# A change to a kernel

A Trainium2 kernel in raw Bass. Each change is traced through the code before it is run; then its result is given, and at the end why.

## The inputs

From the reference program:

~~~python
kernel_name = 'mk_xattn_ffn_d4_seqx_r8_94c0ba'
~~~

The reference program's inputs, by name, type and shape:

~~~text
x: float32 [32, 64, 128]
ctx_1024: float32 [32, 64, 128]
L0_xattn_ln1_g: float32 [128]
L0_xattn_ln1_b: float32 [128]
L0_xattn_ln2_g: float32 [128]
L0_xattn_ln2_b: float32 [128]
L0_xattn_Wq: float32 [128, 1024]
L0_xattn_Wkv: float32 [128, 2048]
L0_xattn_Wo: float32 [1024, 128]
L0_ffn_ln_gamma: float32 [128]
L0_ffn_ln_beta: float32 [128]
L0_ffn_fc1_q: int32 [128, 512]
L0_ffn_fc1_scales: float32 [1, 512]
L0_ffn_fc1_bias: float32 [512]
L0_ffn_fc2_q: int32 [512, 128]
L0_ffn_fc2_scales: float32 [4, 128]
L0_ffn_fc2_bias: float32 [128]
L1_xattn_Wq: float32 [128, 128]
L1_xattn_bq: float32 [128]
L1_xattn_Wk: float32 [128, 128]
L1_xattn_bk: float32 [128]
L1_xattn_Wv: float32 [128, 128]
L1_xattn_bv: float32 [128]
L1_xattn_Wo: float32 [128, 128]
L1_xattn_bo: float32 [128]
L1_ffn_w_r1: float32 [128, 32]
L1_ffn_b_r1: float32 [32]
L1_ffn_w_r2: float32 [32, 8]
L1_ffn_b_r2: float32 [8]
L1_ffn_w_h1: float32 [128, 32]
L1_ffn_b_h1: float32 [32]
L1_ffn_w_h2: float32 [32, 1]
L1_ffn_b_h2: float32 [1]
L1_ffn_expert_w1: float32 [8, 256, 64]
L1_ffn_expert_b1: float32 [8, 64]
L1_ffn_expert_w2: float32 [8, 64, 384]
L1_ffn_expert_b2: float32 [8, 384]
L1_ffn_w_s1: float32 [256, 64]
L1_ffn_b_s1: float32 [64]
L1_ffn_w_s2: float32 [64, 384]
L1_ffn_b_s2: float32 [384]
L1_ffn_shared_weight: float32 []
L1_ffn_w_f1: float32 [128, 256]
L1_ffn_b_f1: float32 [256]
L1_ffn_w_f2: float32 [256, 128]
L1_ffn_b_f2: float32 [128]
L1_ffn_integration_weight: float32 [128]
L1_ffn_mu: float32 [128]
L2_xattn_Wq: float32 [128, 128]
L2_xattn_bq: float32 [128]
L2_xattn_Wk: float32 [128, 128]
L2_xattn_bk: float32 [128]
L2_xattn_Wv: float32 [128, 128]
L2_xattn_bv: float32 [128]
L2_xattn_Wo: float32 [128, 128]
L2_xattn_bo: float32 [128]
L2_ffn_W_in: float32 [128, 512]
L2_ffn_b_in: float32 [512]
L2_ffn_W_out: float32 [512, 128]
L2_ffn_b_out: float32 [128]
L3_xattn_Wq: float32 [128, 128]
L3_xattn_bq: float32 [128]
L3_xattn_Wk: float32 [128, 128]
L3_xattn_bk: float32 [128]
L3_xattn_Wv: float32 [128, 128]
L3_xattn_bv: float32 [128]
L3_xattn_Wo: float32 [128, 128]
L3_xattn_bo: float32 [128]
L3_ffn_gate_w: float32 [8, 128]
L3_ffn_weight: float32 [8, 128, 128]
~~~

## The kernel

This version passes the check below. Parts that the changes do not touch are left out, as marked.

~~~python
from contextlib import ExitStack
import numpy as np
import concourse.bass as bass
from concourse import mybir
F32 = mybir.dt.float32
BF16 = mybir.dt.bfloat16
I32 = mybir.dt.int32
U32 = mybir.dt.uint32
ALU = mybir.AluOpType
ACT = mybir.ActivationFunctionType
AX = mybir.AxisListType
B, S, D = 32, 64, 128
P = 128
TILES = B * S // P
BANKS = 8
# ... lines 16 to 19 left out
DH2 = D // H2
# ... lines 21 to 51 left out
        for fills, job, n, k in jobs:
# ... lines 53 to 57 left out
        self.at, self.banks, self.per_pair = {}, banks or {}, None
    def bank(self, job, t):
        b = self.banks[job]
        return b[t.n] if isinstance(b, dict) else b[t.n % 2]
    def before(self, job, t, more=0):
# ... lines 63 to 68 left out
    at, n = {}, 0
    for name, width in parts:
        at[name] = (n, width)
# ... lines 72 to 94 left out
def build(nc, A, out, stop=99):
    banks = Banks()
    ctx = ExitStack()
    with ctx:
        def sb(name, shape, dt=F32):
            return ctx.enter_context(nc.sbuf_tensor(name, shape, dt))
# ... lines 101 to 107 left out
        cT = sb("cT", [P, B * S])
# ... lines 109 to 120 left out
        def col(table, at, name, i=0, n=1):
# ... lines 122 to 136 left out
        twiceb = sb("twiceb", [P, P], BF16)
        m1b = sb("m1b", [P, P], BF16)
        m23b = sb("m23b", [P, 2, 512], BF16)
# ... lines 140 to 175 left out
        psum = ctx.enter_context(nc.psum_tensor("psum", [P, BANKS, 512], F32))
        def ps(k, n=512, m=0):
            return psum[:, k, m:m + n]
        full = [sem(f"bank_full{k}") for k in range(BANKS)]
        free = [sem(f"bank_free{k}") for k in range(BANKS)]
        def fill(pe, plan, job, t):
            pe.wait_ge(free[plan.bank(job, t)], plan.before(job, t, 1))
# ... lines 183 to 193 left out
        LOADS = [("w0qk0", *half_qk(0)), ("x_tok", x_tok[:, 0:EARLY], A["x_tok"][:, 0:EARLY]), ("ident", const[:, 0:P], A["const"][:, 0:P]),
# ... lines 195 to 197 left out
                 ("w0q", w0q[:, :, :], A["w0q"]), ("cT", cT[:, :], A["cT"]), ("wa", wa[:, :], A["wa"]),
# ... lines 199 to 207 left out
        def sp_load_be2(sp):
# ... lines 209 to 212 left out
            sel = A["const"][0:E, slice(CONST["sel"][0], CONST["sel"][0] + EC * P)].rearrange("e (c h k) -> e c h k", c=EC, h=2)
# ... lines 214 to 221 left out
        def sp_load_w1f(sp):
            def put(name, src, rows=slice(0, P), a=0, width=None):
# ... lines 224 to 235 left out
            low, high = slice(0, HE), slice(HE, P)
# ... lines 237 to 302 left out
        def act_setup_rest(act):
            nc.scalar.activation(dv("tanh"), vec("shared"), ACT.Tanh, scale=0.5).then_inc(sw_tanh, 1)
            for n, scale in enumerate((D ** -0.5, DH2 ** -0.5, DH2 ** -0.5)):
# ... lines 306 to 309 left out
        def dve_setup(dve):
            have(dve, "const")
            nc.vector.tensor_copy(identb[:, :], ident)
            for r in (slice(0, S), slice(S, P)):
                nc.vector.tensor_copy(twiceb[r, :].rearrange("p (b k) -> p b k", b=2), ident[r, r].unsqueeze(1).to_broadcast((S, 2, S)))
            nc.vector.tensor_copy(m1b[:, :], mat(const, CONST, "m1"))
            for n in range(2):
                m = nc.vector.tensor_copy(m23b[:, n, :].rearrange("p (h k) -> p h k", k=S),
# ... lines 318 to 411 left out
        class Tail:
            def __init__(self, plan, bias, double=False, affine=None, ready=None, job="lnt", norm=None):
# ... lines 414 to 496 left out
        FRONT_BANKS = {"h": 5, "qk": 4, "s0a": 0, "s0b": 1, "s1a": 2, "s1b": 3, "s": 5, "v": 7, "fo": 6, "out": 4, "q0": 5, "q1": 6, "q2": 7, "pt": 4,
                       "t0a": 0, "t0b": 1, "key": 5, "lat": 7, "lnt": 6, "u0a": 4, "u0b": 5, "att": 1, "l1": 6, "t1a": 2, "t1b": 3, "q3": 0,
# ... lines 499 to 501 left out
        FRONT_PE = [("h", 8), ("qk", 9), ("score", 4), ("as", 9), ("fo", 8), ("out", 5), ("queries", 3), ("pt", 9), ("turn0", 4), ("key", 3),
                    ("lat", 2), ("lnt", 7), ("u0", 4), ("att", 9), ("l1", 8), ("turn1", 4), ("q3", 3), ("l2", 10), ("u1", 4), ("ou", 9)]
        FRONT_ACT = [("h", 8), ("qk", 9), ("exp0", 4), ("e1", 9), ("exp1", 4), ("pt", 9), ("turn0", 4), ("key", 3), ("lat", 2), ("lnt", 7),
                     ("u0", 4), ("l1", 8), ("turn1", 4), ("l2", 10), ("u1", 4)]
        FRONT_DVE = [("add2", 10), ("max0", 4), ("silu", 8), ("max1", 4), ("as", 9), ("own", 0), ("ctx", 1), ("add1", 8), ("again", 6), ("inv0", 4),
                     ("p", 9), ("add0", 5), ("inv1", 4), ("queries", 3), ("apply", 0), ("apply2", 10), ("turn0", 4), ("apply1", 8), ("ctx apply", 1),
                     ("att", 9), ("apply0", 5), ("again apply", 6), ("turn1", 4), ("q3", 3)]
        FRONT_POOL = [("root2", 10), ("own", 0), ("ctx", 1), ("root1", 8), ("again", 6), ("probs0", 4), ("root0", 5), ("probs1", 4), ("bias0", 6),
# ... lines 510 to 555 left out
        def wgt(n, w):
            return mat(wa, WA, f"a{n}{w}")
# ... lines 558 to 594 left out
        def front_pe(pe, kind, n_tile):
# ... lines 596 to 605 left out
            if kind == "qk":
                k = a0.bank("qk", t)
                if t.n == 0:
                    have(pe, "wa", "cT")
                    pe.wait_ge(consts_ready, 1)
                fill(pe, a0, "qk", t)
                nc.tensor.matmul(ps(k, P, P), wgt(1, "k"), cols(cT, t), start=True, stop=True)
                lnT_of(pe, tail_f0, t)
                nc.tensor.matmul(ps(k, P), wgt(1, "q"), cols(lnT, t), start=True, stop=True).then_inc(full[k], 1)
# ... lines 615 to 628 left out
            if kind == "as":
# ... lines 630 to 632 left out
                stored(pe, a0, "qk", t)
# ... lines 634 to 636 left out
                nc.tensor.matmul(ps(k, P), cols(cT, t), wgt(1, "v"), start=True, stop=True).then_inc(full[k], 1)
# ... lines 638 to 686 left out
            if kind == "lnt":
# ... lines 688 to 709 left out
            if kind == "ou":
# ... lines 711 to 713 left out
                nc.tensor.matmul(ps(k, D), y1[u], wgt(1, "o"), start=True, stop=True).then_inc(full[k], 1)
# ... lines 715 to 725 left out
        def front_act(act, kind, n_tile):
# ... lines 727 to 739 left out
            if kind == "qk":
                u, k = a1_slot(t), a0.bank("qk", t)
                if t.n == 0:
                    act.wait_ge(bqs_ready, 3)
                filled(act, a0, "qk", t)
# ... lines 745 to 777 left out
            if kind == "lnt":
# ... lines 779 to 814 left out
        def largest(dve, t, b):
            filled(dve, a0, f"s{b}a", t)
            filled(dve, a0, f"s{b}b", t)
            nc.vector.tensor_reduce(negmax0[:, b, :], psum[:, 2 * b:2 * b + 2, :].rearrange("p a (g k) -> p (a g) k", g=4),
# ... lines 819 to 824 left out
        def front_dve(dve, kind, n_tile):
# ... lines 826 to 843 left out
            if kind == "own":
# ... lines 845 to 899 left out
        def probs(pool, t, b):
            pool.wait_ge(a0_rsum, t.times(2, b + 1))
            for half in range(2):
                g = slice(4 * half, 4 * half + 4)
                pool.tensor_tensor(p0[:, b, g, :], e0[:, b, g, :], rsum0[:, b, g].unsqueeze(2).to_broadcast((P, 4, P)),
                                   ALU.mult).then_inc(a0_probs, 1)
        def front_pool(pool, kind, n_tile):
# ... lines 907 to 909 left out
            if kind == "own":
# ... lines 911 to 960 left out
        def front_dve_run(dve):
            for step in range(FULL_STEPS):
# ... lines 963 to 965 left out
                if step == FIRST_SCORES:
                    first = ("own", "ctx", "max0", "max1", "inv0", "queries")
# ... lines 968 to 983 left out
        SIDE = {"A": slice(0, HE), "B": slice(HE, P)}
        def turns():
            return [((0, 0), None, 1, None), ((1, 0), (0, 0), None, None), ((0, 1), (1, 0), None, None), ((1, 1), (0, 1), 2, None),
                    ((2, 0), (1, 1), 3, 0), ((3, 0), (2, 0), None, 1), ((2, 1), (3, 0), None, None), ((3, 1), (2, 1), None, None)]
        def pe_turn(new, old, routed, ended):
            def at(kind, arg=None):
                return [(kind, *new, arg)]
            def of(kind):
                return [(kind, *old, None)] if old else []
            first = [] if new[0] or new[1] else [("R", 0, 0, None)]
            order = first + (at("O") if new[1] == 0 and new[0] else []) + at("H", 0) + at("H", 1)
            order += [("L", 0, 0, None)] + at("H", 2) + at("H", 3) + at("H", "s") + [("R", 1, 0, None)] + at("O") if first else []
            if new[1] == 0:
                order += at("M", "A0") + at("M", "B0")
                order += (at("H", 2) if not first else []) + at("M", "A1") + (at("H", 3) if not first else []) + at("M", "B1")
                order += (at("H", "s") if not first else []) + at("M", "A2") + at("M", "B2") + at("M", "AB")
            else:
                order += at("H", 2) + at("H", 3) + at("H", "s")
            order += of("F") + ([("L" if first else "R", routed, 0, None)] if routed else []) + at("B", BETA) + at("X", BETA)
            order += [("L", routed, 0, None)] if routed and not first else []
            order += [("Z", ended, 1, None)] if ended is not None else []
            if new[1] == 0:
                order += of("ha") + of("G") + at("W") + at("B", GATE) + at("X", GATE)
            else:
                order += at("B", GATE) + at("X", GATE) + of("ha") + of("G") + at("B", ALPHA) + at("X", ALPHA)
            return order
        def scaled_by_act(c, it):
            return it != c % 2 and (c, it) != (N1 - 2, 1)
        def act_turn(new, old, routed, ended):
            def at(kind, arg=None):
                return [(kind, *new, arg)]
            def of(kind):
                return [(kind, *old, None)] if old else []
            first = [] if new[0] or new[1] else [("R", 0, 0, None)]
            if new[1] == 0:
                order = first + (at("O") if new[0] else []) + at("H", 0) + at("H", 1) + at("M", "A0") + at("M", "B0") + at("H", 2) + at("M", "A1")
                order += at("H", 3) + at("M", "B1") + at("H", "s") + at("M", "A2") + at("M", "B2") + at("M", "AB")
            else:
                order = at("H", 0) + at("H", 1) + at("H", 2) + at("H", 3) + at("H", "s")
            order += of("F") + ([("R", routed, 0, None)] if routed and not first else []) + at("C", BETA)
            routing = [("K", routed, 0, None)] if routed and not first else []
            if new[1] == 0:
                order += of("ha") + at("D") + at("W") + routing + at("C", GATE)
            else:
                order += at("D") + routing + at("C", GATE) + of("ha") + (of("G") if scaled_by_act(*old) else []) + at("C", ALPHA)
            return order
        def dve_turn(new, old, routed, ended):
            def at(kind, arg=None):
                return [(kind, *new, arg)]
            def of(kind):
                return [(kind, *old, None)] if old else []
            first = [] if new[0] or new[1] else [("L", 0, 0, None), ("K", 0, 0, None)]
            order = first
            for m in MASKS:
                order = order + at("M", m)
            if old and old[1] == 0:
                order += of("V")
            order += [("L", 1, 0, None), ("K", 1, 0, None)] if first else []
            order += at("err") + at("clamp") + ([("L", routed, 0, None)] if routed and not first else [])
            routing = [("K", routed, 0, None)] if routed and not first else []
            if new[1] == 0:
                order += of("G") + ([("Z", ended, 1, None)] if ended is not None else []) + at("S") + routing + at("U") + at("E")
            else:
                order += at("S") + routing + of("G") + at("U") + at("E") + at("P")
            return order
        LAST, PREV = N1 - 1, N1 - 2
        def of_last(kind, arg=None):
            return (kind, LAST, 1, arg)
        def of_prev(kind):
            return (kind, PREV, 1, None)
        PE_END = [of_last("B", BETA), of_last("X", BETA), ("lnt0", 0), ("lnt0", 1), of_last("B", GATE), of_last("X", GATE),
                  ("lnt0", 2), ("lnt0", 3), of_last("B", ALPHA), of_last("X", ALPHA), of_prev("ha"), of_prev("G"), ("qk", 0), ("qk", 1),
                  ("s", 0), ("v", 0), of_last("F"), ("v", 1), of_last("ha"), ("s", 1), ("qk", 2), of_last("G"), ("lnt0", 4), of_prev("Z"),
                  ("t", 0), ("qk", 3), of_last("Z")]
        ACT_END = [of_last("C", BETA), ("lnt0", 0), ("lnt0", 1), of_last("D"), ("lnt0", 2), ("lnt0", 3), of_last("C", GATE),
                   of_last("C", ALPHA), of_prev("ha"), ("qk", 0), ("qk", 1), ("v", 0), of_last("F"), ("v", 1), of_last("ha"), ("exp table", 0),
                   ("qk", 2), ("s", 0), ("lnt0", 4), ("t", 0), ("qk", 3), ("s", 1)]
        DVE_END = [of_last("err"), ("own", 0), ("own", 1), ("apply", 0), ("apply", 1), ("own", 2), ("own", 3), of_last("clamp"), ("apply", 2),
                   ("apply", 3), ("own", 4), of_last("S"), ("apply", 4), of_last("U"), of_last("E"), of_last("P"), ("max", 0), ("s", 0), of_prev("G"),
                   ("max", 1), ("s", 1), ("own", 5), of_prev("Z"), of_last("G"), ("apply", 5), of_last("Z")]
        POOL_END = [("root", 0), ("root", 1), ("own", 0), ("own", 1), ("root", 2), ("root", 3), ("own", 2), ("own", 3), ("root", 4), ("own", 4), ("km", 0), ("km", 1),
                    ("km", 2), ("root", 5), ("own", 5), ("km", 3)]
# ... lines 1066 to 1072 stand in the diff
        ATT_LAST = 9
        DRAIN_PE = [("lnt", 11), ("K", 0), ("av", 14), ("ot", 13), ("v", 15), ("t", 15), ("out", 13), ("lnt", 12), ("ot", 14), ("av", 15), ("out", 14),
                    ("ot", 15), ("out", 15), ("lnt", 13), ("K", 1), ("lnt", 14), ("V", 0), ("lnt", 15)]
        DRAIN_ACT = [("lnt", 11), ("ot", 13), ("v", 15), ("t", 15), ("ot", 14), ("Kh", 0), ("lnt", 12), ("Kh", 1), ("ot", 15), ("Kh", 2), ("lnt", 13),
                     ("Kh", 3), ("lnt", 14), ("Kh", 4), ("lnt", 15)]
        DRAIN_DVE = [("tail", 12), ("rsum", 14), ("av", 14), ("add", 13), ("stats", 13), ("largest", 0), ("rsum", 15), ("av", 15), ("add", 14),
                     ("stats", 14), ("tail", 13), ("add", 15), ("stats", 15), ("tail", 14), ("largest", 1), ("tail", 15), ("largest", 2)]
        DRAIN_BANKS = {("K", 0): 7, ("av", 14): 1, ("ot", 13): 3, ("out", 13): 3, ("lnt", 12): 0, ("ot", 14): 6, ("out", 14): 6, ("av", 15): 2, ("K", 1): 1,
                       ("ot", 15): 3, ("lnt", 13): 0, ("out", 15): 3, ("V", 0): 5, ("lnt", 14): 0, ("lnt", 15): 0}
        def drained(order, drain):
            rest = [x for x in drain if x[0] not in ("K", "V", "Kh", "largest")]
            at = order.index(rest[0])
            assert sorted(order[at:]) == sorted(rest), (order[at:], rest)
            return order[:at] + drain
        def att_steps(order, done=()):
            return [x for step in range(TILES + ATT_LAST) for x in ((kind, step - lag) for kind, lag in order)
                    if 0 <= x[1] < TILES and x not in done]
        def att_plain(order):
            return att_steps([(kind, lag) for kind, lag in order if kind not in ("lnt0", "own", "apply", "root")])
        def att_outputs(kind):
            return {"s": ["s0", "s1", "s2", "s3"], "t": ["t1", "t0"]}.get(kind, [kind])
        def outputs(x):
            kind, c, it, arg = x
            if kind == "H":
                return [f"h{it}{arg}"]
            if kind == "M":
                return [f"m{it}{arg}"]
            if kind == "B":
                return [f"c{it}A{arg}", f"c{it}B{arg}"]
            if kind == "X":
                return [f"c{it}s{p}" for p in shared_parts(it, arg)]
            return {"R": ["rh"], "L": ["lg"], "O": ["oh"], "W": ["cwA", "cwB"], "Z": ["xo"], "F": [f"hh{it}", f"f1{it}0", f"f1{it}1"],
                    "ha": [f"ha{it}"], "G": [f"f2{it}"]}[kind]
        def shared_parts(it, p):
            return {BETA: (BETA, GATE), GATE: (ALPHA,) if it else (), ALPHA: ()}[p]
        def front(kind, n):
            return ("front", kind, n)
        def of_first(kind, arg=None):
            return (kind, 0, 0, arg)
        PE_MIX = [front("qk", 11), front("h", 12), front("as", 11), of_first("R"), front("out", 15), of_first("H", 0), front("lnt", 13),
                  front("fo", 12), of_first("H", 1), front("pt", 11), of_first("L"), of_first("H", 2), front("att", 11), front("h", 13),
                  of_first("H", 3), front("l1", 12), front("ou", 11), of_first("H", "s"), front("l2", 10), front("lnt", 14), ("R", 1, 0, None),
                  front("fo", 13), of_first("O"), front("h", 14), of_first("M", "A0"), of_first("M", "B0"), front("l1", 13),
                  of_first("M", "A1"), of_first("M", "B1"), front("lnt", 15), of_first("M", "A2"), front("l2", 11), of_first("M", "B2"),
                  ("L", 1, 0, None), of_first("M", "AB"), front("fo", 14), front("h", 15), of_first("B", BETA), front("l1", 14),
                  of_first("X", BETA), front("qk", 12), of_first("W"), front("fo", 15), front("as", 12), of_first("B", GATE),
                  of_first("X", GATE), front("l1", 15)]
        ACT_MIX = [front("qk", 11), front("h", 12), front("lnt", 13), front("e1", 11), ("gelu table", 0), of_first("R"), of_first("H", 0),
                   front("pt", 11), of_first("H", 1), of_first("K"), of_first("H", 2), front("h", 13), of_first("H", 3), front("l1", 12),
                   front("l2", 10), front("lnt", 14), of_first("H", "s"), of_first("O"), ("R", 1, 0, None), front("h", 14), of_first("M", "A0"), of_first("M", "B0"), front("l1", 13),
                   of_first("M", "A1"), of_first("M", "B1"), front("lnt", 15), of_first("M", "A2"), front("l2", 11), of_first("M", "B2"),
                   of_first("M", "AB"), front("h", 15), ("K", 1, 0, None), front("l1", 14), of_first("C", BETA), front("qk", 12),
                   of_first("D", 12), of_first("W"), of_first("C", GATE), front("l1", 15)]
        DVE_MIX = [front("add2", 10), front("as", 11), front("silu", 12), front("add0", 15), front("apply2", 10), front("p", 11),
                   front("add1", 12), front("again", 14), front("apply0", 15), front("apply1", 12), of_first("L"), front("again apply", 14),
                   front("att", 11), of_first("K"), front("silu", 13), front("again", 15), front("add2", 11), front("add1", 13),
                   front("again apply", 15), front("apply1", 13), front("apply2", 11), of_first("M", "A0"), front("silu", 14), of_first("M", "B0"),
                   of_first("M", "A1"), of_first("M", "B1"), of_first("M", "A2"), front("add1", 14), of_first("M", "B2"),
                   of_first("M", "AB"), ("L", 1, 0, None), front("apply1", 14), of_first("err"), front("silu", 15), ("K", 1, 0, None),
                   of_first("clamp"), front("as", 12), front("add1", 15), of_first("S"), front("apply1", 15), of_first("U"), front("p", 12),
                   of_first("E")]
        POOL_MIX = [("clear", 0), ("root2", 10), ("bias0", 14), ("root0", 15), ("root1", 12), ("again", 14), ("bias1", 12), ("again", 15),
                    ("root1", 13), ("bias0", 15), ("root2", 11), ("bias1", 13), ("root1", 14), ("bias1", 14), ("root1", 15), ("bias1", 15),
                    ("root2", 12), ("root2", 13), ("root2", 14), ("root2", 15)]
        LATE_TILES = {(1, 0): 13, (0, 1): 14, (1, 1): 15, (2, 0): 16}
        def put(order, new, at):
            out = []
            for x in order:
                out += [x]
                out += [front(kind, n) for after, kind, n in at if (x[:3] == (after[0], *new) and x[3] == after[1]) or after == x]
            return out
        def with_late(order, new, engine):
            n = LATE_TILES.get(new)
            if n is None:
                return order
            old = n - 1
            of_old = next((x[1:3] for x in order if x[0] == "F"), (0, 0))
            at = {"pe": [(("H", 1), "pt", old), (("H", 2) if new[1] else ("M", "B0"), "att", old), (("H", "s") if new[1] else ("M", "AB"), "ou", old), (("B", BETA), "l2", old),
                         (("X", BETA), "qk", n), (("G", *of_old, None) if new[1] == 0 else ("B", GATE), "as", n)],
                  "act": [(("H", 1), "pt", old), (("F", *of_old, None), "l2", old), (("C", BETA), "qk", n)],
                  "dve": [(("M", "B0" if new[1] else "A0"), "att", old), (("M", "A2"), "add2", old), (("M", "AB"), "apply2", old), (("clamp", None), "as", n),
# ... lines 1154 to 1171 left out
        a2_pe, a2_act, a2_dve, a2_pool = (att_steps(order, done) for order, done in (
            (ATT_PE, pe_order), (ATT_ACT, act_order), (ATT_DVE, dve_order), (ATT_POOL, POOL_END)))
# ... lines 1174 to 1220 left out
        def w1(name, a=0, b=None, rows_=slice(0, P)):
# ... lines 1222 to 1234 left out
        def f1_pe(pe, x):
# ... lines 1236 to 1247 left out
            if kind == "L":
                k = start("lg")
                stored(pe, f1, "rh", t)
                for i in range(TC):
                    m = nc.tensor.matmul(ps(k, E, E * i), f1_rb[:, n, i * P:(i + 1) * P], w1("r2", rows_=slice(0, 32)), start=True, stop=True)
                m.then_inc(full[k], 1)
            if kind == "O":
                k = start("oh")
                pe.wait_ge(f1_onehot[n], nth(c, 1, 1))
                bank = psum[0:96, k, :].bitcast(BF16)
# ... lines 1258 to 1322 left out
        def f1_act(act, x):
# ... lines 1324 to 1328 left out
            if kind == "R":
                k = take("rh")
                nc.scalar.activation(f1_rb[:, n, :], psum[0:32, k, :], ACT.Gelu, bias=vec("b_r1")[0:32, :]).then_inc(free[k], 1)
# ... lines 1332 to 1334 left out
            if kind == "O":
                k = take("oh")
                nc.scalar.activation(f1_ohT[:, n, :], psum[0:96, k, :].bitcast(BF16)[:, 0:C1], ACT.Copy).then_inc(free[k], 1)
# ... lines 1338 to 1373 left out
            if kind == "F":
                k, r = take(f"hh{it}"), SIDE["B"]
                nc.scalar.activation(f1_bb[r, n, 0, :], psum[r, k, :], ACT.Gelu, bias=col(v1f, VECS, "b_h1")[r, :]).then_inc(free[k], 1)
# ... lines 1377 to 1387 left out
        def f1_dve(dve, x, chain):
# ... lines 1389 to 1478 left out
            if kind == "P":
                for i, parts in ((slice(0, 1), "s"), (slice(1, 3), "AB")):
# ... lines 1481 to 1551 left out
        pool_parts.append(f1_pool_run)
        pe_parts.append(f1_pe_run)
        act_parts.append(f1_act_run)
        dve_parts.append(f1_dve_run)
        def f1_over(eng):
            for c in range(N1 - 2, N1):
                stored(eng, f1, "xo", At(c))
        def sp_load_later(sp):
            f1_over(sp)
            for name, dst, src in LATER:
                sp.dma_start(dst, src).then_inc(loaded[name], 16)
        sp_parts.append(sp_load_later)
        HALF = H2 // 2
        QUAD = H2 // 4
        used["n"] = ARENA - (2 * 2 * HALF * 18 + HALF + QUAD)
        Vx = carve(2 * 2 * HALF * 18).rearrange("p (u g c) -> p u g c", u=2, c=18)
        head8 = carve(HALF)
        head4 = carve(QUAD)
        a_cleared, a_half, a_built = sem("a_cleared"), sem("a_half"), sem("a_built")
        v3 = w0[:, NW3F + 8:NW3F + 8 + B * S]
        km3 = [x.rearrange("p (i b h k) -> p i b h k", i=TC, b=2, h=QUAD) for x in (
            sclA[:, :, :].rearrange("p h d -> p (h d)"), prjB[:, :, :].rearrange("p h d -> p (h d)"), ctx_tok[:, :], w1f[:, 0:B * S])]
        bk3 = sb("bk3", [P, QUAD])
        v3_built = sem("v3_built")
        ahead = {}
        last_tiles = {}
        def form_keys(pe, plan, job, at, c):
            k = plan.bank(job, at)
            fill(pe, plan, job, at)
            nc.tensor.matmul(ps(k), wgt(3, "k"), cT[:, c * C1:(c + 1) * C1], start=True, stop=True).then_inc(full[k], 1)
        def form_values(pe, plan, job, at, c):
            k = plan.bank(job, at)
            fill(pe, plan, job, at)
            for i in range(TC):
                for b in range(2):
                    for r in range(2):
                        w = wgt(3, "v").rearrange("p (g q c) -> p g q c", q=2, c=DH2)[:, :, r, :]
                        x = cT[:, c * C1 + i * P + b * S:c * C1 + i * P + (b + 1) * S]
                        m = nc.tensor.matmul(psum[r * S:(r + 1) * S, k, i * P + b * S:i * P + (b + 1) * S], x, w, start=True, stop=True)
            m.then_inc(full[k], 1)
        def keep_keys(act, c, pieces=range(4)):
            plan, job, at = ahead["K", c]
            k = plan.bank(job, at)
            filled(act, plan, job, at)
            if c == 0:
                act.wait_ge(a_half, 3)
            for h in pieces:
                m = nc.scalar.activation(km3[c][:, :, :, h, :], ps(k).rearrange("p (i b k) -> p i b k", i=TC, b=2), ACT.Identity,
                                         bias=bk3[:, h:h + 1], scale=head4[:, h:h + 1])
                if h == QUAD - 1:
                    m.then_inc(free[k], 1)
        def keep_values(act, c):
            plan, job, at = ahead["V", c]
            k = plan.bank(job, at)
            filled(act, plan, job, at)
            nc.scalar.activation(v3[:, c * C1:(c + 1) * C1], ps(k), ACT.Copy).then_inc(free[k], 1)
        def kept(eng, what, t):
            stored(eng, *ahead[what, t.n // TC])
        def attention(n, before, bias, own=None):
            late = own is not None
            a = f1 if late else a3
            if late:
                before = Tail(a, own, job="lnt0", norm=normF)
            tail = Tail(a, bias, norm=normA if late else normE)
            used["n"] = 10 * C1 if late else 21 * C1
            km = carve(2 * 2 * QUAD * S).rearrange("p (u b h k) -> p u b h k", u=2, b=2, h=QUAD)
            qT2 = carve(2 * P).rearrange("p (u q) -> p u q", u=2)
            e2 = carve(2 * H2 * S).rearrange("p (u h k) -> p u h k", u=2, h=H2)
            pT2 = carve(2 * HALF * P).rearrange("p (u g q) -> p u g q", u=2, g=HALF)
            o2 = carve(2 * D).rearrange("p (u d) -> p u d", u=2)
            oT2 = carve(P)
            rs2 = carve(2 * H2).rearrange("p (u h) -> p u h", u=2)
            max2 = carve(2 * H2).rearrange("p (u h) -> p u h", u=2)
            kT2 = carve(2 * P).rearrange("p (u k) -> p u k", u=2) if late else None
            assert used["n"] <= (24 * C1 if late else ARENA - (2 * 2 * HALF * 18 + HALF + QUAD)), used
            spread, maxed, exped, inverted = (sem(f"a{n}_{x}") for x in ("spread", "max", "exp", "rsum"))
            def on_pe(pe, kind, n_tile):
                t = At(n_tile)
                if (kind, n, n_tile) in ATT_CLOCK:
                    fill(pe, a, kind, t)
# ... lines 1632 to 1641 stand in the diff
                    else:
                        pe.wait_ge(spread, t.times(1, 1))
                    keys = km3[t.n // TC][:, t.n % TC, :, :, :] if n == 3 else km[:, u, :, :, :]
                    for i in range(4):
                        r, k = slice(i * 32, (i + 1) * 32), a.bank(f"s{i}", t)
                        for b in range(2):
                            m = nc.tensor.matmul(psum[b * S:(b + 1) * S, k, 0:QUAD * S], qT2[r, u, b * S:(b + 1) * S],
                                                 keys[r, b, :, :].rearrange("p h k -> p (h k)"), start=False, stop=True)
                        m.then_inc(full[k], 1)
                if kind == "K":
                    form_keys(pe, a, "K", t, t.n)
                if kind == "V":
                    form_values(pe, a, "V", t, t.n)
                if kind == "lnt":
                    tail.turn(pe, t)
                if kind == "v":
# ... lines 1658 to 1667 stand in the diff
                    fill(pe, a, "ot", t)
                    stored(pe, a, "av", t)
                    nc.tensor.transpose(ps(k, P), o2[:, t.n % 2, :], ident).then_inc(full[k], 1)
                if kind == "t":
                    pe.wait_ge(exped, t.times(1, 1))
                    for i in (1, 0):
                        k = a.bank(f"t{i}", t)
                        fill(pe, a, f"t{i}", t)
                        for j in range(4):
                            h = i * HALF + 2 * j
                            m = nc.tensor.transpose(ps(k, P, j * P), e2[:, t.n % 2, h:h + 2, :].rearrange("p h k -> p (h k)"), ident)
                        m.then_inc(full[k], 1)
                if kind == "out":
                    k = a.bank("out", t)
                    fill(pe, a, "out", t)
                    stored(pe, a, "ot", t)
                    nc.tensor.matmul(ps(k, D), oT2, wgt(n, "o"), start=True, stop=True).then_inc(full[k], 1)
                if kind == "av":
                    u, k = t.n % 2, a.bank("av", t)
                    fill(pe, a, "av", t)
                    if n == 3:
                        pe.wait_ge(v3_built, t.n + 1)
                    else:
                        stored(pe, a, "v", t)
                    for i in range(2):
                        stored(pe, a, f"t{i}", t)
                    for g in range(HALF):
                        for b in range(2):
                            for q in (slice(b * S, b * S + 32), slice(b * S + 32, (b + 1) * S)):
                                m = nc.tensor.matmul(psum[q, k, g * 18:(g + 1) * 18], pT2[:, u, g, q], Vx[:, u, b * HALF + g, :],
                                                     start=True, stop=True)
                    m.then_inc(full[k], 1)
                if kind == "qk":
                    k = a.bank("qk", t)
                    if t.n == 0:
                        have(pe, "cT")
                    fill(pe, a, "qk", t)
                    if n == 2:
                        nc.tensor.matmul(ps(k, P, P), wgt(n, "k"), cols(cT, t), start=True, stop=True)
                    lnT_of(pe, before, t)
                    nc.tensor.matmul(ps(k, P), wgt(n, "q"), cols(lnT, t), start=True, stop=True).then_inc(full[k], 1)
                if kind == "lnt0":
                    before.turn(pe, t)
            def on_act(act, kind, n_tile):
                t = At(n_tile)
                if kind == "exp table":
                    act.preload_act_table(ACT.Exp)
                if kind == "lnt":
                    tail.store(act, t)
                if kind == "Kh":
                    keep_keys(act, t.n // QUAD, [t.n % QUAD])
                if kind == "v":
                    u = t.n % 2
                    if n == 3:
                        kept(act, "V", t)
                        x, done = cols(v3, t), v3_built
                    else:
                        filled(act, a, "v", t)
                        x, done = ps(a.bank("v", t), D), free[a.bank("v", t)]
                    if t.n == 0 and n == 2:
                        act.wait_ge(a_built, 2)
                    if t.n >= 2:
                        filled(act, a, "av", t - 2)
                    for r in range(2):
                        rows_ = slice(r * S, (r + 1) * S)
                        m = nc.scalar.activation(Vx[rows_, u, :, r * 9:r * 9 + DH2], x[rows_, :].rearrange("p (g c) -> p g c", c=DH2), ACT.Copy)
                    m.then_inc(done, 1)
                if kind == "ot":
                    k = a.bank("ot", t)
                    filled(act, a, "ot", t)
                    nc.scalar.activation(oT2, ps(k, P), ACT.Copy).then_inc(free[k], 1)
                if kind == "t":
                    u = t.n % 2
                    for i in (1, 0):
                        k = a.bank(f"t{i}", t)
                        filled(act, a, f"t{i}", t)
                        nc.scalar.activation(pT2[:, u, 4 * i:4 * i + 4, :], ps(k), ACT.Copy).then_inc(free[k], 1)
                if kind == "qk":
                    u, k = t.n % 2, a.bank("qk", t)
                    filled(act, a, "qk", t)
# ... lines 1748 to 1751 left out
                    nc.scalar.activation(qT2[:, u, :], ps(k, P), ACT.Identity, bias=bqs[:, n - 1:n], scale=DH2 ** -0.5).then_inc(free[k], 1)
                if kind == "lnt0":
# ... lines 1754 to 1758 left out
            def on_dve(dve, kind, n_tile):
                t = At(n_tile)
                if kind == "own":
# ... lines 1762 to 1764 left out
                if kind == "max":
# ... lines 1766 to 1768 left out
                    s = psum[:, 0:4, 0:QUAD * S].rearrange("p a (h k) -> p a h k", k=S)
# ... lines 1770 to 1774 left out
                if kind == "s":
# ... lines 1776 to 1779 left out
                    nc.vector.tensor_tensor(e2[:, u, :, :].rearrange("p (a h) k -> p a h k", h=QUAD), psum[:, 0:4, 0:QUAD * S].rearrange("p a (h k) -> p a h k", k=S),
                                            max2[:, u, :].rearrange("p (a h) -> p a h", h=QUAD).unsqueeze(3).to_broadcast((P, 4, QUAD, S)), ALU.subtract) \
# ... lines 1782 to 1785 left out
                if kind == "rsum":
                    filled(dve, a, "av", t)
                    o = ps(a.bank("av", t), H2 * 9).rearrange("p (h c) -> p h c", c=9)
                    nc.vector.reciprocal(rs2[:, t.n % 2, :], o[:, :, DH2]).then_inc(inverted, 1)
# ... lines 1790 to 1795 left out
                if kind == "av":
                    u, k = t.n % 2, a.bank("av", t)
                    if t.n >= 2:
                        filled(dve, a, "ot", t - 2)
                    dve.wait_ge(inverted, t.times(1, 1))
                    o = ps(k, H2 * 9).rearrange("p (h c) -> p h c", c=9)
                    nc.vector.tensor_tensor(o2[:, u, :].rearrange("p (h c) -> p h c", c=DH2), o[:, :, 0:DH2],
                                            rs2[:, u, :].unsqueeze(2).to_broadcast((P, H2, DH2)), ALU.mult).then_inc(free[k], 1)
                if kind == "apply":
                    before.apply(dve, t)
            def on_pool(pool, kind, n_tile):
# ... lines 1807 to 1809 left out
                if kind == "km":
                    u = t.n % 2
                    stored(pool, a, "qk", t)
# ... lines 1813 to 1816 left out
                    pool.tensor_tensor(km[:, u, :, :, :], kT2[:, u, :].rearrange("p (b k) -> p b k", b=2).unsqueeze(2).to_broadcast((P, 2, QUAD, S)),
                                       head4.unsqueeze(1).unsqueeze(3).to_broadcast((P, 2, QUAD, S)), ALU.mult).then_inc(spread, 1)
# ... lines 1819 to 1822 left out
                if kind == "own":
# ... lines 1824 to 1828 left out
            def dve_build(dve):
# ... lines 1830 to 1833 left out
                nc.vector.tensor_tensor(head4, head8[:, 0:QUAD], head8[:, QUAD:HALF], ALU.add).then_inc(a_half, 1)
                dve.wait_ge(a_half, 2)
                nc.vector.tensor_scalar(bk3[:, :], head4, vec("a3_bk"), None, ALU.mult).then_inc(a_half, 1)
                nc.vector.tensor_copy(Vx.rearrange("p u g (r c) -> p (u g) r c", c=9)[:, :, :, DH2],
# ... lines 1838 to 1854 left out
        ATT_CLOCK = {('av', 2, 15): 2, ('ot', 2, 15): 2, ('out', 2, 15): 1, ('lnt', 3, 14): 5, ('ot', 3, 15): 2}
        tail_a2 = attention(2, None, [mat(rows, ROWS, "f2_bo")], own=[crow[:, 0, :]])
# ... lines 1857 to 1879 left out
        LATE_BANKS = {"s0": 0, "s1": 1, "s2": 2, "s3": 3, "ot": 4, "t1": 7, "t0": 6, "qk": 6, "out": 4, "f2 out": 5, "f2 turn": 7, "lnt": 7, "av": 4, "p0": 7, "p1": 6, "f3 gate": 5}
        LATE_JOBS = {"f2 out": "out", "f2 turn": "lnt", "f3 gate": "gate"}
# ... lines 1882 to 1884 left out
        LATE_PE = [("f3 gate", 0), ("s", 5), ("qk", 4), ("ot", 7), ("t", 6), ("out", 7), ("f3 p", 0), ("f2 out", 2), ("f2 turn", 3), ("av", 6),
                   ("lnt", 8)]
        LATE_ACT = [("qk", 4), ("ot", 7), ("t", 6), ("v", 5), ("f3 p", 0), ("f2 round", 0), ("f2 store", 3), ("s", 5), ("f3 tanh", 0), ("lnt", 8)]
        LATE_DVE = [("f3 top", 0), ("max", 5), ("f2 apply", 3), ("tail", 8), ("add", 7), ("s", 5), ("stats a", 7), ("f3 p", 0), ("f2 add", 2),
                    ("rsum", 6), ("stats b", 7), ("f2 stats a", 2), ("av", 6), ("f2 stats b", 2), ("f2 whole", 0), ("f3 weights", 0)]
# ... lines 1890 to 1945 left out
        def f2_largest(dve, i):
            stored(dve, tail_a2.plan, "lnt", At(PARTS2[i + 1] - 1))
            m = nc.vector.tensor_reduce(sm("x_parts", i, 1), lnT[:, PARTS2[i] * P:PARTS2[i + 1] * P], AX.X, ALU.max, apply_absolute_value=True)
            f2_link(dve, m)
        def f2_dve_first(dve):
            def link(m):
                f2_link(dve, m)
            def top(name, plan, job, done):
                k = plan.bank(job, T0)
                filled(dve, plan, job, T0)
                nc.vector.tensor_reduce(sm(name)[0:1, :], psum[0:1, k, 0:P], AX.X, ALU.max).then_inc(done, 1)
# ... lines 1957 to 1994 left out
        def largest_row(pe, name, plan, job, own):
            k = plan.bank(job, T0)
            fill(pe, plan, job, T0)
            pe.wait_ge(own, 1)
            nc.tensor.transpose(psum[0:1, k, 0:P], sm(name), ident).then_inc(full[k], 1)
# ... lines 2000 to 2135 left out
        def f3_act(act, kind, n):
            if kind == "f3 tanh":
                act.wait_ge(f3_gap, n + 1)
                nc.scalar.activation(tanh3[:, slice(*G3[n])], gap3[:, slice(*G3[n])], ACT.Tanh, scale=0.5).then_inc(f3_tanh, 1)
# ... lines 2140 to 2156 left out
        def f3_dve(dve, kind, n, count):
# ... lines 2158 to 2161 left out
            if kind == "f3 top":
                a, b = G3[n]
                r, n_ = slice(a, b), b - a
# ... lines 2165 to 2182 left out
            if kind == "f3 weights":
                r, n_ = slice(*G3[n]), G3[n][1] - G3[n][0]
# ... lines 2185 to 2317 left out
def _constants():
# ... lines 2319 to 2327 left out
    return _columns(CONST, NCONST, {
        "ident": np.eye(P), "two": (p[:, None] % S == np.arange(S)[None, :]), "head": (p[:, None] // DH2 == np.arange(H2)[None, :]),
# ... lines 2330 to 2334 left out
def kernel(**i):
# ... lines 2336 to 2352 left out
    arrays = {
        "x_tok": _tokens(i["x"]), "ctx_tok": _tokens(i["ctx_1024"]),
        "cT": i["ctx_1024"].reshape(B * S, D).T,
# ... lines 2356 to 2382 left out
~~~

## The check

Each version is built for the chip and then run in the instruction-level simulator with its race detector on. The run must end, and the outputs must be finite and agree with the reference within bounds. A version can fail by a data race, a semaphore race, a deadlock, NaN or inf, wrong values, a read of memory that it has not written, or a refusal by the build. The simulator fills memory that was never written with NaN and refuses most reads of bytes that still belong to an earlier tile.

## Change 1, to the kernel above

~~~diff
--- before.py
+++ after.py
@@ -1066,7 +1066,7 @@
         END_BANKS = {("ha1", PREV): 7, ("f21", PREV): 4, ("hh1", LAST): 5, ("f110", LAST): 6, ("f111", LAST): 7, ("ha1", LAST): 5,
                      ("f21", LAST): 6, ("xo", PREV): 4, ("xo", LAST): 4}
         ATT_BANKS = {"s0": 0, "s1": 1, "s2": 2, "s3": 3, "lnt": 4, "v": 6, "ot": 7, "t1": 5, "t0": 4, "out": 7, "av": 6, "qk": 7, "lnt0": 5}
-        ATT_PE = [("s", 4), ("lnt", 9), ("v", 5), ("ot", 7), ("t", 5), ("out", 7), ("av", 6), ("qk", 2), ("lnt0", 1)]
+        ATT_PE = [("s", 4), ("lnt", 9), ("ot", 7), ("t", 5), ("out", 7), ("v", 5), ("av", 6), ("qk", 2), ("lnt0", 1)]
         ATT_ACT = [("lnt", 9), ("v", 5), ("ot", 7), ("t", 5), ("qk", 2), ("lnt0", 1), ("s", 4)]
         ATT_DVE = [("own", 0), ("max", 4), ("tail", 8), ("add", 7), ("s", 4), ("rsum", 6), ("stats", 7), ("av", 6), ("apply", 0)]
         ATT_POOL = [("root", 0), ("km", 2), ("tail", 7), ("bias", 8), ("own", 1)]
@@ -1632,10 +1632,14 @@
                     keep_clock(pe, a.bank(kind, t), ATT_CLOCK[kind, n, n_tile])
                 if kind == "s":
                     u = t.n % 2
-                    for i in (0, 2, 1, 3):
-                        r = slice(i // 2 * S, (i // 2 + 1) * S)
-                        fill(pe, a, f"s{i}", t)
-                        nc.tensor.matmul(ps(a.bank(f"s{i}", t), QUAD * S), twiceb[r, :], m23b[r, n - 2, 0:QUAD * S], start=True, stop=False)
+                    for own in range(2):
+                        for i in ((1, 0, 3, 2) if own else range(4)):
+                            r, job = slice(i * 32, (i + 1) * 32), f"s{i ^ own}"
+                            if not own:
+                                fill(pe, a, job, t)
+                            for b in range(2):
+                                nc.tensor.matmul(psum[b * S:(b + 1) * S, a.bank(job, t), 0:QUAD * S], twiceb[r, b * S:(b + 1) * S],
+                                                 m23b[r, n - 2, 0:QUAD * S], start=not own, stop=False)
                     stored(pe, a, "qk", t)
                     if n == 3:
                         kept(pe, "K", t)
@@ -1658,10 +1662,10 @@
                     k = a.bank("v", t)
                     fill(pe, a, "v", t)
                     for b in range(2):
-                        for r in range(2):
-                            w = wgt(n, "v").rearrange("p (g q c) -> p g q c", q=2, c=DH2)[:, :, r, :]
-                            m = nc.tensor.matmul(psum[r * S:(r + 1) * S, k, b * S:(b + 1) * S], cT[:, t.n * P + b * S:t.n * P + (b + 1) * S],
-                                                 w, start=True, stop=True)
+                        for i in range(4):
+                            w = wgt(n, "v").rearrange("p (g q c) -> p g q c", q=2, c=DH2)[:, :, i // 2, :]
+                            x = t.n * P + b * S + i % 2 * 32
+                            m = nc.tensor.matmul(psum[i * 32:(i + 1) * 32, k, b * S:(b + 1) * S], cT[:, x:x + 32], w, start=True, stop=True)
                     m.then_inc(full[k], 1)
                 if kind == "ot":
                     k = a.bank("ot", t)
~~~

### Trace

1. The diff, hunk by hunk.
 - Hunk 1: `ATT_PE` moves `("v", 5)` from before `("ot", 7)` to after `("out", 7)`. It concerns bank 6 (v, av), bank 7 (ot, out, qk), banks 5 and 4 (t1, t0), and their `full`/`free` semaphores. `ATT_ACT` is a context line and stays the same.
 - Hunk 2: in `on_pe` kind "s", four 64-row bias matmuls become sixteen 32-row ones over banks 0 to 3, with two visits per bank. Operands are `twiceb`, `m23b`; `fill` runs only on the first visit.
 - Hunk 3: kind "v", four matmuls of 64 output partitions become eight of 32 output partitions, into bank 6, reading `cT` and `wgt(n, "v")`.

2. Hunk 2, values. Does each score bank still receive the same bias? The old line contracted rows `i // 2 * S` onward, 64 of them, against `twiceb[r, :]`, an identity repeated for both column halves. The new one does s0 with rows 0:32 (own=0, i=0), then with rows 32:64 (own=1, i=1, job `s0`). s1 takes rows 32:64, then 0:32. s2 takes 64:96, then 96:128; s3 takes 96:128, then 64:96. Each bank sees exactly the two quarters of half `i // 2`, each row once, so the sum is the old 64-row product. The operand shapes are [32, 64] and [32, 256], the output [64, 256]; both operands start at the same partition i*32. Values agree.

3. Hunk 2, accumulate bits. Could a second `start` erase a first group? `start=not own` is true for b=0 and b=1 of one bank. The outputs are partitions 0:64 and 64:128, so quadrants 0,1 and 2,3. The Trainium skill's PSUM page says that the zero region is the bank times the quadrants written, so the b=1 start leaves b=0's bits alone. The own=1 writes and the later score matmuls use `start=False` over bits already set, so they add. That closes it.

4. Hunk 2, row tiles. Can two row tiles meet in one bank? The first pass ends with i=3 on s3 (two matmuls); the second begins with i=1 on s0, then i=0 on s1, i=3 on s2, i=2 on s3. Between the two writes to s0 stand six matmuls on other banks; likewise s1, s2 go through distances of 6, and s3 too. The writes are all on one PE queue, whose matmuls start and complete in program order. The score loop then reuses s0 first, again at distance. Overlap is not shown by the printed lines. `fill` for each job is still issued before its first write, and no increment has moved: `m.then_inc(full[k], 1)` after the scores remains the only one.

5. Hunk 3, values. For b=0: i=0 writes partitions 0:32 from `cT` columns t.n*128+0, q index 0; i=1 writes 32:64 from +32, q 0; i=2 writes 64:96 from +0, q 1; i=3 writes 96:128 from +32, q 1. The old r=0 wrote 0:64 from +0..63 with q 0, and r=1 wrote 64:128 with q 1. Identical cells; b=1 adds 64 to the columns in both PSUM and `cT`. Each i starts in its own quadrant for b=0, and b=1 starts again in it, clearing bits only; nothing accumulates, so the data stays. One `then_inc(full[k], 1)` on the last matmul still follows, in PE order. No fault.

6. Hunk 1, the bank order. Bank 6 fills are v then av. Step 6 of `att_steps` gives v(1), av(0), step 7 gives v(2), av(1), both before and after. Bank 7 stays ot, out, qk. The counts of `full`/`free` per bank therefore do not change. `drained` asserts on sorted lists from `("lnt", 11)` on: step 20 holds lnt 11, ot 13, t 15, out 13, v 15, av 14, the same set as before, so this assertion still holds for the list.

7. Hunk 1, waits across queues. Does anything between PE's old and new place for v depend on ACT having passed v? PE for attention 2 takes `att_steps` of `ATT_PE`, minus the items already in `pe_order`; ACT takes those of `ATT_ACT`. `PE_END` and `ACT_END` hold ("v", 0) and ("v", 1), so v(2) is the first v taken from these lists on both sides, at step 7.
 - PE at step 7: s(3), ot(0), t(2), out(0), v(2), av(1), ...
 - ACT at step 7: v(2), ot(0), t(2), ...
 PE's out runs `stored(pe, a, "ot", t)` before its matmul, so it needs ACT's `nc.scalar.activation(oT2, ps(k, P), ACT.Copy).then_inc(free[k], 1)` for ot(0).
 ACT's v for n == 2 runs `filled(act, a, "v", t)`, so it needs PE's `m.then_inc(full[k], 1)` of v(2).

8. Following it. PE issues ot(0), incrementing `full[7]`; ACT cannot take it, since its in-order stream stands at v(2). PE goes on to t(2) and then stops at the latest at out(0), waiting for `free[7]` from ACT's ot(0). ACT waits on `full[6]` for v(2); so far bank 6 has v(0), v(1), av(0) of this attention. v(2) stands after out(0) on PE. The cycle is PE out(0) -> ACT ot(0) -> ACT v(2) -> PE v(2) -> PE out(0).

9. Could another increment satisfy either wait? `full[6]` is incremented per fill of bank 6, and all later fills come from the blocked PE stream. `free[7]` after ot(0) comes only from ACT's ot copy. DVE and Pool satisfy neither: DVE's av reader frees bank 6, not fills it, and its add frees bank 7 only after out(0). In the old order v(2) came before out(0), so ACT got past v and then to ot; there the cycle did not exist. Middle trip, step 12: PE out(5) before v(7), ACT v(7) before ot(5); the same shape. Step 20 goes through `DRAIN_PE`, with v(15) before out(13), which would be sound but is never reached. For n == 3 ACT's v uses `kept`, so that attention has no such edge.

10. Weighing. Hunks 2 and 3 look equivalent in value, flags and counts. Hunk 1 closes a wait cycle between PE and ACT at step 7 of attention 2, on every schedule, because both streams are in order. Lines 1154 to 1171 and 1174 to 1220 are left out, but the lists they take come from `ATT_PE` and `ATT_ACT` as printed. The forecast is a deadlock, before any output can be compared.

Verdict before the run: it deadlocks (chance of passing: 4 in 100).

### Result

The version failed with a data race.

~~~text
PsumBankConflict: PSUM bank conflict (core 0): PE WRITE(psum) and the earlier PE WRITE(psum) both use PSUM bank 0, partitions 0-31, and nothing orders them: the earlier instruction is PE instruction #1951 and engine PE is only synchronized with PE instructions through #1948. PSUM collision: two Tensor Engine matmuls from different row tiles (stationary operands at SBUF partitions 0 and 32, tiling mode 32x64) write the same PSUM bank quadrant (partitions 0-63 and 0-63) without ordering. The PE array runs different row tiles of one tiling mode concurrently; on trn2 this is NRT error 1004 (PSUM_COLLISION) at 4 or more fp32 columns per matmul and silently wrong sums at 1-2 columns.
Prior Instruction I-3448 :  PE Matmult wait:S[bank_free0]>=80 out=[dt.float32@psum_set:[[4096, 64], [1, 256]]] in=[dt.bfloat16@m23b_set:[[1024, 32], [1, 256]], dt.bfloat16@twiceb_set:[[128, 32], [1, 64]]] start_tensor_calc=True stop_tensor_calc=False tile_size=(32, 64) tile_position=(0, 0) 
Current Instruction I-3459 :  PE Matmult out=[dt.float32@psum_set:[[4096, 64], [1, 256]]] in=[dt.bfloat16@m23b_set+32768:[[1024, 32], [1, 256]], dt.bfloat16@twiceb_set+4096:[[128, 32], [1, 64]]] start_tensor_calc=False stop_tensor_calc=False tile_size=(32, 64) tile_position=(32, 0) 
~~~

## Trying a fix

The message pairs I-3448, stationary at partition 0, with I-3459, at partition 32; both write bank 0, partitions 0-63, in mode 32x64. In kind "s" the `own` passes fill s0 first from rows 0:32, then from rows 32:64, and s1 to s3 alike. Queue order does not separate row tiles of one mode, so step 4 erred. The scores, also 32x64, would clash with whichever pass used the other row tile. The repair must give each bank one bias row tile. A wait would need another semaphore, which the build has not got. Contracting all 64 rows at once does it and keeps the output halves. Separately, steps 7 and 8 hold: putting ot before v in `ATT_ACT` opens that cycle and keeps the new PE order.

~~~diff
--- before.py
+++ after.py
@@ -1068,5 +1068,5 @@
         ATT_BANKS = {"s0": 0, "s1": 1, "s2": 2, "s3": 3, "lnt": 4, "v": 6, "ot": 7, "t1": 5, "t0": 4, "out": 7, "av": 6, "qk": 7, "lnt0": 5}
         ATT_PE = [("s", 4), ("lnt", 9), ("ot", 7), ("t", 5), ("out", 7), ("v", 5), ("av", 6), ("qk", 2), ("lnt0", 1)]
-        ATT_ACT = [("lnt", 9), ("v", 5), ("ot", 7), ("t", 5), ("qk", 2), ("lnt0", 1), ("s", 4)]
+        ATT_ACT = [("lnt", 9), ("ot", 7), ("v", 5), ("t", 5), ("qk", 2), ("lnt0", 1), ("s", 4)]
         ATT_DVE = [("own", 0), ("max", 4), ("tail", 8), ("add", 7), ("s", 4), ("rsum", 6), ("stats", 7), ("av", 6), ("apply", 0)]
         ATT_POOL = [("root", 0), ("km", 2), ("tail", 7), ("bias", 8), ("own", 1)]
@@ -1633,12 +1633,10 @@
                 if kind == "s":
                     u = t.n % 2
-                    for own in range(2):
-                        for i in ((1, 0, 3, 2) if own else range(4)):
-                            r, job = slice(i * 32, (i + 1) * 32), f"s{i ^ own}"
-                            if not own:
-                                fill(pe, a, job, t)
-                            for b in range(2):
-                                nc.tensor.matmul(psum[b * S:(b + 1) * S, a.bank(job, t), 0:QUAD * S], twiceb[r, b * S:(b + 1) * S],
-                                                 m23b[r, n - 2, 0:QUAD * S], start=not own, stop=False)
+                    for i in (0, 2, 1, 3):
+                        r, job = slice(i // 2 * S, (i // 2 + 1) * S), f"s{i}"
+                        fill(pe, a, job, t)
+                        for b in range(2):
+                            nc.tensor.matmul(psum[b * S:(b + 1) * S, a.bank(job, t), 0:QUAD * S], twiceb[r, b * S:(b + 1) * S],
+                                             m23b[r, n - 2, 0:QUAD * S], start=True, stop=False)
                     stored(pe, a, "qk", t)
                     if n == 3:
~~~

Each score bank now takes its bias from one 64-row tile, in two output halves that start different quadrants, so no start clears the other half. The scores follow in another tiling mode, as the passing version already had it with 64-row bias matmuls. ACT now frees ot before it waits for v, so PE's out can run and reach v. The risk left is a merge of `ATT_ACT` in left-out lines. No semaphore is added; a pass is likely. Chance of passing: 87 in 100.

The patched version passed the check.

The run confirms the patched version under the check; it was not run on a chip. The bank part cures the fault: each bank's bias has one row tile. It gives up the 32-row split, keeping the output halves. Hunk 3 and the `ATT_ACT` reorder were not tested alone. "The repair must" is too strong: a completion wait between passes, with another before the scores, would also order them. That a wait "would need another semaphore, which the build has not got" is not shown: no printed line counts free semaphores.

## Why change 1 failed

The rule, in the message and in the Trainium skill's PSUM page: different row tiles of one tiling mode may not write one bank quadrant at the same time, and software must order them. Before change 1, each bank took its bias from one 64-row tile, and its scores followed in another mode.

On a chip, the page measures error 1004 for such writes that overlap at 4 or more columns; these have 256. Whether this pair overlaps with seven matmuls between is not run, so harm is unclear.

The trace in hindsight. Step 4 raised the right question and closed it wrongly: "The writes are all on one PE queue, whose matmuls start and complete in program order." Ordered starts and ends do not exclude overlap. Distance was taken as ordering, without looking for a wait on PE's own completion. `slice(i * 32, (i + 1) * 32)` with `f"s{i ^ own}"` shows rows 0 and 32 meeting in bank 0, with no such wait between the passes.

The cycle of steps 7 to 9 stands on the printed lists, but `pe_order` and `act_order` are set in left-out lines, and no run showed it. It was ranked first wrongly: `PE_END` already holds `("s", 0)`, ahead of the step-7 cycle, and the message's `m23b` addresses, without the `n` offset, agree with attention 2. The patched version lacks that cycle, since `ATT_ACT` now takes `("ot", 7)` before `("v", 5)`. Step 6 lists v(1) in step 6, though `PE_END` already did it; the counts are unaffected.

To carry over. When matmuls from different row tiles of one tiling mode write one PSUM bank quadrant, check that a wait, direct or through another engine, or an explicit drain puts the later one after the earlier one's completion; queue order and intervening matmuls do not count as either.
